# Rescheduling the weight-scale statistics, the constant-row copies and the first context projections across the scalar, vector and tensor engines

A Trainium2 kernel in raw Bass, reviewed for correctness before it was run.

## The reference

~~~python
import numpy as np
import jax
import jax.numpy as jnp
def _softmax(x, axis=-1):
    return jax.nn.softmax(x, axis=axis)
def _gelu(x):
    return jax.nn.gelu(x, approximate=True)
def _silu(x):
    return jax.nn.silu(x)
def _sigmoid(x):
    return jax.nn.sigmoid(x)
def _layernorm(x, axis=-1, eps=1e-05):
    m = jnp.mean(x, axis=axis, keepdims=True)
    v = jnp.var(x, axis=axis, keepdims=True)
    return (x - m) / jnp.sqrt(v + eps)
def _scatter_add(tgt, idx, src, axis=0):
    return tgt.at[idx].add(src)
def _segment_sum(src, seg, n):
    return jax.ops.segment_sum(src, seg, n)
kernel_name = 'mk_flamingo_gated_d1_seqx_r4_f62d6f'
def setup_inputs(seed: int=0):
    np.random.seed(seed)
    _w = jnp.asarray
    def _rec_inputs():
        import jax
        import jax.numpy as jnp
        _rk = jax.random.key(seed)
        x = 7.22e-05 + 1 * jax.random.normal(jax.random.fold_in(_rk, 1), (16, 100, 512), jnp.float32)
        _lenS = 100 - jax.random.randint(jax.random.fold_in(_rk, 7), (16,), 0, max(1, 100 // 4) + 1, jnp.int32)
        _lenS2 = 361 - jax.random.randint(jax.random.fold_in(_rk, 8), (16,), 0, max(1, 361 // 4) + 1, jnp.int32)
        _ctx_2048P = jax.random.normal(jax.random.fold_in(_rk, 11), (16, 16, 512), jnp.float32)
        _ctx_2048c = jax.random.dirichlet(jax.random.fold_in(_rk, 511), 0.3 * jnp.ones((16,), jnp.float32), (16, 361))
        _ctx_2048t = jnp.einsum('bsk,bkd->bsd', _ctx_2048c, _ctx_2048P)
        _ctx_2048t = _ctx_2048t * jax.lax.rsqrt(jnp.mean(jnp.square(_ctx_2048t)) + 1e-12) * 0.953939
        ctx_2048 = 4.13588e-05 + 0.999923 * (_ctx_2048t + 0.3 * jax.random.normal(jax.random.fold_in(_rk, 611), (16, 361, 512), jnp.float32))
        _validS = jnp.arange(100)[None, :] < _lenS[:, None]
        _validS2 = jnp.arange(361)[None, :] < _lenS2[:, None]
        _causal = jnp.tril(jnp.ones((100, 100), dtype=bool))
        mask_BxS2_bf1 = jnp.ones((16, 361), dtype=bool)
        _g = jax.random.normal(jax.random.fold_in(_rk, 9001), (2, 1), jnp.float32)
        _g = jnp.sign(_g) * jnp.maximum(jnp.abs(_g), 1.0) + (_g == 0) * 1.0
        g_xattn = _g[0]
        g_ffn = _g[1]
        return (x, ctx_2048, mask_BxS2_bf1, g_xattn, g_ffn)
    x, ctx_2048, mask_BxS2_bf1, g_xattn, g_ffn = _rec_inputs()
    def _L0_xattn_setup():
        import jax, jax.numpy as jnp
        import numpy as np
        import math
        D_MODEL = 512
        N_Q_HEADS = 16
        N_KV_HEADS = 4
        HEAD_DIM = D_MODEL // N_Q_HEADS
        B = 4
        S = 256
        def _alibi_slopes(num_heads):
            n = 2 ** int(math.floor(math.log2(num_heads)))
            m0 = 2.0 ** (-8.0 / n)
            return m0 ** jnp.arange(1, n + 1, dtype=jnp.float32)
        key = jax.random.key(seed)
        ks = jax.random.split(key, 8)
        xavier = lambda k, fi, fo: jax.random.normal(k, (fi, fo), jnp.float32) * math.sqrt(2.0 / (fi + fo))
        return {'query': jax.random.normal(ks[0], (B, S, D_MODEL), jnp.float32), 'key': jax.random.normal(ks[1], (B, S, D_MODEL), jnp.float32), 'value': jax.random.normal(ks[2], (B, S, D_MODEL), jnp.float32), 'mask': jnp.ones((B, S), dtype=bool), 'Wq': xavier(ks[3], D_MODEL, N_Q_HEADS * HEAD_DIM), 'Wk': xavier(ks[4], D_MODEL, N_KV_HEADS * HEAD_DIM), 'Wv': xavier(ks[5], D_MODEL, N_KV_HEADS * HEAD_DIM), 'Wo': xavier(ks[6], D_MODEL, D_MODEL)}
    _L0_xattn_all = _L0_xattn_setup()
    _L0_xattn_in = {k: v for k, v in _L0_xattn_all.items() if k in ('Wq', 'Wk', 'Wv', 'Wo')}
    del _L0_xattn_all
    def _L0_ffn_setup():
        import jax, jax.numpy as jnp
        import numpy as np
        EPS = 1e-05
        RMS_EPS = 1e-06
        def activation_quant(x, num_bits=8):
            qn = -2 ** (num_bits - 1)
            qp = 2 ** (num_bits - 1) - 1
            xf = x.astype(jnp.float32)
            s = qp / jnp.clip(jnp.max(jnp.abs(xf), axis=-1, keepdims=True), EPS, None)
            return (jnp.clip(jnp.round(xf * s), qn, qp) / s).astype(x.dtype)
        def weight_quant(w):
            wf = w.astype(jnp.float32)
            s = 1.0 / jnp.clip(jnp.mean(jnp.abs(wf)), EPS, None)
            return (jnp.clip(jnp.round(wf * s), -1.0, 1.0) / s).astype(w.dtype)
        def bit_linear(x, w):
            qx = x + jax.lax.stop_gradient(activation_quant(x) - x)
            qw = w + jax.lax.stop_gradient(weight_quant(w) - w)
            return jnp.einsum('bsh,oh->bso', qx, qw)
        def rms_norm(x, weight, eps=RMS_EPS):
            xf = x.astype(jnp.float32)
            var = jnp.mean(xf * xf, axis=-1, keepdims=True)
            return weight * (xf * jax.lax.rsqrt(var + eps)).astype(x.dtype)
        key = jax.random.key(seed)
        k1, k2, k3, k4 = jax.random.split(key, 4)
        B, S, H, I = (2, 512, 512, 2048)
        scale = 1.0 / np.sqrt(H)
        return {'x': jax.random.normal(k1, (B, S, H), dtype=jnp.float32), 'w_gate': jax.random.normal(k2, (I, H), dtype=jnp.float32) * scale, 'w_up': jax.random.normal(k3, (I, H), dtype=jnp.float32) * scale, 'w_down': jax.random.normal(k4, (H, I), dtype=jnp.float32) * (1.0 / np.sqrt(I)), 'ln_weight': jnp.ones((I,), dtype=jnp.float32)}
    _L0_ffn_all = _L0_ffn_setup()
    _L0_ffn_in = {k: v for k, v in _L0_ffn_all.items() if k in ('w_gate', 'w_up', 'w_down', 'ln_weight')}
    del _L0_ffn_all
    return {'x': x, 'ctx_2048': ctx_2048, 'mask_BxS2_bf1': mask_BxS2_bf1, 'g_xattn': g_xattn, 'g_ffn': g_ffn, 'L0_xattn_Wq': _L0_xattn_in['Wq'], 'L0_xattn_Wk': _L0_xattn_in['Wk'], 'L0_xattn_Wv': _L0_xattn_in['Wv'], 'L0_xattn_Wo': _L0_xattn_in['Wo'], 'L0_ffn_w_gate': _L0_ffn_in['w_gate'], 'L0_ffn_w_up': _L0_ffn_in['w_up'], 'L0_ffn_w_down': _L0_ffn_in['w_down'], 'L0_ffn_ln_weight': _L0_ffn_in['ln_weight']}
def reference(x, ctx_2048, mask_BxS2_bf1, g_xattn, g_ffn, L0_xattn_Wq, L0_xattn_Wk, L0_xattn_Wv, L0_xattn_Wo, L0_ffn_w_gate, L0_ffn_w_up, L0_ffn_w_down, L0_ffn_ln_weight):
    import jax
    import jax.numpy as jnp
    def _L0_xattn_ref(query, key, value, mask, Wq, Wk, Wv, Wo):
        import jax, jax.numpy as jnp
        import numpy as np
        import math
        D_MODEL = 512
        N_Q_HEADS = 16
        N_KV_HEADS = 4
        HEAD_DIM = D_MODEL // N_Q_HEADS
        B = 4
        S = 256
        def _alibi_slopes(num_heads):
            n = 2 ** int(math.floor(math.log2(num_heads)))
            m0 = 2.0 ** (-8.0 / n)
            return m0 ** jnp.arange(1, n + 1, dtype=jnp.float32)
        b, q_len, d = query.shape
        kv_len = key.shape[1]
        G = N_KV_HEADS
        Hpg = N_Q_HEADS // G
        dh = HEAD_DIM
        Q = (query @ Wq).reshape(b, q_len, G, Hpg, dh)
        K = (key @ Wk).reshape(b, kv_len, G, dh)
        V = (value @ Wv).reshape(b, kv_len, G, dh)
        Q = Q / math.sqrt(dh)
        scores = jnp.einsum('bqghd,bkgd->bghqk', Q, K)
        rel = jnp.arange(kv_len, dtype=jnp.float32)[None, :] - jnp.arange(q_len, dtype=jnp.float32)[:, None]
        m = _alibi_slopes(N_Q_HEADS).reshape(1, G, Hpg, 1, 1)
        scores = scores + m * rel[None, None, None]
        neg = jnp.finfo(scores.dtype).min
        scores = jnp.where(mask[:, None, None, None, :], scores, neg)
        w = jax.nn.softmax(scores, axis=-1)
        out = jnp.einsum('bghqk,bkgd->bqghd', w, V)
        out = out.reshape(b, q_len, G * Hpg * dh)
        return out @ Wo
    def _L0_ffn_ref(x, w_gate, w_up, w_down, ln_weight):
        import jax, jax.numpy as jnp
        import numpy as np
        EPS = 1e-05
        RMS_EPS = 1e-06
        def activation_quant(x, num_bits=8):
            qn = -2 ** (num_bits - 1)
            qp = 2 ** (num_bits - 1) - 1
            xf = x.astype(jnp.float32)
            s = qp / jnp.clip(jnp.max(jnp.abs(xf), axis=-1, keepdims=True), EPS, None)
            return (jnp.clip(jnp.round(xf * s), qn, qp) / s).astype(x.dtype)
        def weight_quant(w):
            wf = w.astype(jnp.float32)
            s = 1.0 / jnp.clip(jnp.mean(jnp.abs(wf)), EPS, None)
            return (jnp.clip(jnp.round(wf * s), -1.0, 1.0) / s).astype(w.dtype)
        def bit_linear(x, w):
            qx = x + jax.lax.stop_gradient(activation_quant(x) - x)
            qw = w + jax.lax.stop_gradient(weight_quant(w) - w)
            return jnp.einsum('bsh,oh->bso', qx, qw)
        def rms_norm(x, weight, eps=RMS_EPS):
            xf = x.astype(jnp.float32)
            var = jnp.mean(xf * xf, axis=-1, keepdims=True)
            return weight * (xf * jax.lax.rsqrt(var + eps)).astype(x.dtype)
        h = jax.nn.silu(bit_linear(x, w_gate)) * bit_linear(x, w_up)
        h = rms_norm(h, ln_weight)
        return bit_linear(h, w_down)
    x = x + jnp.tanh(g_xattn[0]) * _L0_xattn_ref(_layernorm(x, axis=-1), ctx_2048, ctx_2048, mask_BxS2_bf1, L0_xattn_Wq, L0_xattn_Wk, L0_xattn_Wv, L0_xattn_Wo)
    x = x + jnp.tanh(g_ffn[0]) * _L0_ffn_ref(_layernorm(x, axis=-1), L0_ffn_w_gate, L0_ffn_w_up, L0_ffn_w_down, L0_ffn_ln_weight)
    return x
_drawn_inputs = setup_inputs
def setup_inputs(seed=0):
    import zlib
    import numpy as np
    out = dict(_drawn_inputs(seed))
    spreads = {'L0_ffn_ln_weight': (1.0, 0.2)}
    factors = {}
    for name, (base, spread) in spreads.items():
        noise = np.random.default_rng([zlib.crc32(name.encode()), seed]).standard_normal(out[name].shape)
        drawn = base * np.exp(spread * noise) if base else spread * noise
        out[name] = jnp.asarray(drawn.astype(out[name].dtype))
    for name, factor in factors.items():
        out[name] = (out[name] * factor).astype(out[name].dtype)
    return out
~~~

## The kernel before

This version passed the check below.

Parts that the change does not touch are left out, as marked.

~~~python
from contextlib import ExitStack
import concourse.bass as bass
from concourse import mybir
F32 = mybir.dt.float32
F32R = mybir.dt.float32r
BF16 = mybir.dt.bfloat16
U8 = mybir.dt.uint8
ALU = mybir.AluOpType
ACT = mybir.ActivationFunctionType
AX_X = mybir.AxisListType.X
P = 128
B, SQ, D = 16, 100, 512
SK = 361
SKP = SK + 1
G, HPG, DH = 4, 4, 32
H = G * HPG
HQ = HPG * SQ
C = D // P
F = 2048
FC = F // P
NJ = F // 512
T = B * SQ
NT, TAIL = T // P, T % P
KT = 121
KT_AT = [0, 120, 240]
KT_USED = [120, 120, 121]
UNITS = len(KT_AT) * G
PAIRS = H // 2
ROWS_S = 3 * DH + 5
ROWS = ROWS_S + 2
XG = 4
WCH = 3 * C
QCH = 1024
QN = WCH * F // QCH
MASKED = float(2 ** 100)
ROUND = float(1.5 * 2 ** 23)
LN_EPS, Q_EPS, RMS_EPS = 1e-5, 1e-5, 1e-6
OLD_PAIRS = 3
NORMALISE_BEHIND = [4, 5, 6]
SUMS_BEHIND = [1, 3]
BEHIND = {0: [("s", 1)], 1: [("v", 2)], 2: [("s", 2)], 3: [("t", 0), ("t", 1)], 4: [("t", 2), ("t", 3), ("t", 4)], 5: [("t", 5), ("v", 0), ("t", 6)], 6: [("t", 7), ("s", 0), ("t", 8)], 7: [("t", 9), ("v", 1), ("t", 10),("t", 11)]}
UNITS_OLD = sum(kind == "t" for u in range(OLD_PAIRS) for kind, _ in BEHIND[u])
def flamingo_block(nc, x, ctx_t, mask, gates, wq, wk, wv, wo, w_ffn, ln_w, alibi_q, alibi_k, eye, out):
    base = (nc.sbuf_base + 31) // 32 * 32
    place = [base]
    def at(offset, name, shape, dt):
        return nc.alloc_sbuf_tensor_at(name, shape, dt, offset=offset)
    def size(shape, dt):
        n = 2 if dt == BF16 else 4
        for s in shape[1:]:
            n *= s
        return (n + 31) // 32 * 32
    def new(name, shape, dt):
        t = at(place[0], name, shape, dt)
        place[0] += size(shape, dt)
        return t
    def over(start, *specs):
        got = []
        for name, shape, dt in specs:
            got.append(at(start, name, shape, dt))
            start += size(shape, dt)
        return got, start
    ident = new("ident", [P, P], F32)
    small = new("small", [P, 224], F32)
    ones_keys = new("ones_keys", [P, DH], F32)
    ones_all = new("ones_all", [P, P], F32)
    r_w = place[0]
    w_q = new("w_q", [P, WCH, F], BF16)
    r_o = place[0]
    o_t = new("o_t", [P, HPG, T], F32)
    r_v = place[0]
    v_all = new("v_all", [KT, B, 3 * P], F32)
    r_c = place[0]
    ct = [new(f"ct{i}", [P, C, SKP], F32) for i in range(2)]
    cth0 = new("cth0", [P, C, SKP], F32R)
    ctl0 = new("ctl0", [P, C, SKP], F32R)
    khl = [new(f"khl{i}", [P, 2, SKP], F32R) for i in range(2)]
    wk_f = new("wk_f", [P, C, P], F32)
    wv_f = new("wv_f", [P, C, P], F32)
    wk_h = new("wk_h", [P, C, P], F32R)
    wk_l = new("wk_l", [P, C, P], F32R)
    r_i = place[0]
    quant_in = [new(f"quant_in{i}", [P, QCH], F32) for i in range(2)]
    r_a = place[0]
    qs = [new(f"qs{i}", [ROWS, G, HQ], F32R) for i in range(3)]
    ks = [new(f"ks{i}", [ROWS, G, SKP], F32R) for i in range(3)]
    v_slot = [new(f"v_slot{i}", [KT, 3 * P], F32) for i in range(3)]
    r_p = place[0]
    p_t = new("p_t", [KT, UNITS, HQ], F32)
    (cth1, ctl1), e = over(r_p, ("cth1", [P, C, SKP], F32R), ("ctl1", [P, C, SKP], F32R))
    cth, ctl = [cth0, cth1], [ctl0, ctl1]
    end_a = place[0]
# ... lines 93 to 118 left out
    (wo_f, wo_h, wo_l, lnw, oh, ol), e = over(
        r_c, ("wo_f", [P, HPG, D], F32), ("wo_h", [P, HPG, D], F32R), ("wo_l", [P, HPG, D], F32R),
        ("lnw", [P, F], F32), ("oh", [P, HPG, P], F32R), ("ol", [P, HPG, P], F32R))
    assert e <= r_i
    (xb0, xb1, x1_0, x1_1, xn, xq_f, xq, th0, th1, pp0, pp1), e = over(
# ... lines 124 to 143 left out
    w_abs = cols(WCH)
    w_sum, w_mean, w_scale = cols(3), cols(3), cols(3)
    f_bn, f_mv, f_ve, f_rstd = cols(6), cols(2), cols(1), cols(1)
    f_am, f_amc, f_inv, f_s, f_cx = cols(1), cols(1), cols(1), cols(1), cols(1)
# ... lines 148 to 152 left out
    q_scratch = nc.dram_tensor("q_scratch", [B, 2, P, HQ], F32, kind="Internal").ap()
    k_scratch = nc.dram_tensor("k_scratch", [B, 2, P, SKP], F32, kind="Internal").ap()
    m_scratch = nc.dram_tensor("m_scratch", [B, SK], F32, kind="Internal").ap()
# ... lines 156 to 158 left out
    with ctx:
        def psum(name, shape):
            return ctx.enter_context(nc.psum_tensor(name, shape, F32))
        def sem(name):
            return ctx.enter_context(nc.semaphore(name))
        bank = [psum(f"bank{i}", [P, 512]) for i in range(4)]
        wide = [psum(f"wide{i}", [P, 2, 512]) for i in range(2)]
        bank4 = [wide[0][:, 0, :], wide[0][:, 1, :], wide[1][:, 0, :], wide[1][:, 1, :]]
        pool_passed, dve_passed = sem("pool_passed"), sem("dve_passed")
        const_in = sem("const_in")
# ... lines 169 to 182 left out
        xh_ready, xl_ready = sem("xh_ready"), sem("xl_ready")
        q_done, qh_ready, ql_ready = sem("q_done"), sem("qh_ready"), sem("ql_ready")
        q_stored = [sem(f"q_stored{i}") for i in range(2)]
        abs_loaded = [sem(f"abs_loaded{i}") for i in range(2)]
        abs_done = sem("abs_done")
        wstat = sem("wstat")
        w_total = sem("w_total")
        w_scale_set = sem("w_scale_set")
        quant_loaded = [sem(f"quant_loaded{i}") for i in range(2)]
# ... lines 192 to 218 left out
        out_stored = [sem(f"out_stored{i}") for i in range(2)]
        def pairs_loop(eng, first, count, step):
            with eng.Fori(0, count // 2) as i:
                for j in range(2):
# ... lines 223 to 227 left out
        def ffn_steps(eng, step):
            step(0, 0, 0)
            pairs_loop(eng, 1, 8, step)
            for t, rows in ((9, (P, P, P)), (10, (P, P, TAIL)), (11, (P, TAIL, 0)), (12, (TAIL, 0, 0))):
                step(t, t % 2, t // 2, *rows)
        block = ctx.enter_context(nc.Block())
        @block.sync
        def _(sp):
# ... lines 236 to 253 left out
            def x_step(s, par, turn):
# ... lines 255 to 257 left out
                if s == 3:
                    sp.wait_ge(pads_set, 1)
                    load_ct(0, 0)
                    load_ct(1, 1)
                sp.wait_ge(qh_ready, (s + 1) * HPG)
                sp.wait_ge(ql_ready, (s + 1) * HPG)
                for k in range(XG):
                    sp.dma_start(q_scratch[bass.ds(s * XG + k, 1)].rearrange("o t p n -> p (o t) n"),
# ... lines 266 to 273 left out
            def store_k(b, par):
                sp.wait_ge(kh_ready, b + 1)
                sp.wait_ge(kl_ready, b + 1)
                sp.dma_start(k_scratch[bass.ds(b, 1)].rearrange("o t p n -> p (o t) n"), khl[par][:, :, :].bitcast(F32)).then_inc(k_stored[par], 16)
            def ctx_step(b, par, turn):
                load_ct(b + 2, par)
                store_k(b, par)
            pairs_loop(sp, 0, B - 2, ctx_step)
            def load_qk(b, slot):
                q, k, n = q_scratch[bass.ds(b, 1)], k_scratch[bass.ds(b, 1)], "o t (d g) n -> (o t d) g n"
# ... lines 284 to 306 left out
            def store_max(b, slot):
                sp.wait_ge(nm_ready, b + 1)
                for part in range(2):
                    sp.dma_start(qs[slot][ROWS_S + part:ROWS_S + part + 1, :, :].bitcast(F32).rearrange("p g (h q) -> p (g h) q", h=HPG),
                                 nm_t[H * part:H * part + H, :].bitcast(F32)).then_inc(nm_in, 16)
            def attention_step(b, slot, turn):
# ... lines 313 to 335 left out
            def ffn_step(t, par, turn):
                load_xb(t + 2, par)
                store_out(t, par)
            pairs_loop(sp, 0, 10, ffn_step)
            load_xb(12, 0, TAIL)
            store_out(10, 0)
# ... lines 342 to 346 left out
        def _(pool):
# ... lines 348 to 359 left out
            pool.wait_ge(w_scale_set, 1)
            pool.wait_ge(q_done, B // XG * HPG)
            for m in range(3):
                def quantise(n, par, turn):
# ... lines 364 to 383 left out
                if m < 2:
                    pairs_loop(pool, m * 8, 8, quantise)
                else:
                    pairs_loop(pool, 16, 6, quantise)
                    for n in (22, 23):
                        quantise(n, n % 2, n // 2)
# ... lines 390 to 401 left out
                    pool.wait_ge(h_done, t * NJ + (j + 1))
                    if j == 0 and not (isinstance(t, int) and t == 0):
                        pool.wait_ge(y_ready, t)
                    c = slice(512 * j, 512 * j + 512)
                    nc.gpsimd.tensor_tensor(z[0:rows, c], h2[0:rows, c], lnw[0:rows, c], ALU.mult).then_inc(z_done, 1)
            def rms(t, rows=P):
                pool.wait_ge(rms_var_set, t + 1)
                nc.gpsimd.tensor_tensor(f_r[0:rows], f_var[0:rows], minus_half[0:rows], ALU.pow).then_inc(rms_set, 1)
            def keep_x1(t, par, turn, rows=P):
                pool.wait_ge(x1_ready, t + 1)
                if not (isinstance(t, int) and t < 2):
                    pool.wait_ge(out_stored[par], turn * 16)
                passed()
                nc.gpsimd.tensor_copy(ob[par][0:rows, :], x1[par][0:rows, :]).then_inc(x1_kept, 1)
            def ffn_step(t, par, turn, rows=P, ahead=P, ahead2=P):
                weigh(t, (0, 1), rows)
                if ahead:
                    ln_rstd(t + 1, ahead)
                weigh(t, (2,), rows)
                weigh(t, (3,), rows)
                rms(t, rows)
                keep_x1(t, par, turn, rows)
                if ahead2:
                    o_low(t + 2, ahead2)
            o_low(0)
            ln_rstd(0)
            o_low(1)
            pool.wait_ge(lnw_in, 16)
            ffn_steps(pool, ffn_step)
        @block.scalar
        def _(act):
            def copy_high(dst, src, scale=1.0):
                return nc.scalar.activation(dst, src, ACT.Identity, scale=scale)
            def x_high(s):
                for c in range(C):
                    act.wait_ge(xt_done, s * C + (c + 1))
                    if c == 0 and s > 1:
                        act.wait_ge(q_done, (s - 1) * HPG)
                    copy_high(xh[s % 2][:, c, :], bank[c][:, 0:HQ]).then_inc(xh_ready, 1)
            def sum_abs(n):
                if 0 < n < WCH - 1:
                    act.wait_ge(abs_done, n)
                    act.dma_start(abs_in[(n + 1) % 2][:, :], w_ffn[n + 1]).then_inc(abs_loaded[(n + 1) % 2], 16)
                act.wait_ge(abs_loaded[n % 2], 16 * (n // 2 + 1))
                nc.scalar.activation(abs_in[n % 2][:, :], abs_in[n % 2][:, :], ACT.Abs,
                                     accum_out=w_abs[:, n:n + 1]).then_inc(abs_done, 1)
            def q_high(s):
                for h in range(HPG):
                    act.wait_ge(q_done, s * HPG + (h + 1))
                    if h == 0 and s > 1:
                        act.wait_ge(q_stored[s % 2], 16 * XG * (s // 2))
                    copy_high(qhl[s % 2][:, :, 0, h * SQ:(h + 1) * SQ], bank4[h][:, 0:HQ].rearrange("p (b q) -> p b q", b=XG),
                              scale=float(DH) ** -0.5).then_inc(qh_ready, 1)
                    if h < 3 and s < 3:
                        sum_abs(s * 3 + 3 + h)
            act.wait_ge(wq_in, 16)
            copy_high(wq_h[:, :, :], wq_f[:, :, :]).then_inc(wq_high, 1)
            x_high(0)
            for n in range(3):
                sum_abs(n)
            x_high(1)
            act.wait_ge(wkv_in, 32)
            copy_high(wk_h[:, :, :], wk_f[:, :, :]).then_inc(wk_high, 1)
            act.wait_ge(const_in, 80)
            nc.scalar.activation(gate_t, gate_in, ACT.Tanh).then_inc(gate_done, 1)
            for s in range(B // XG):
                q_high(s)
                if s + 2 < B // XG:
                    x_high(s + 2)
            def split_ctx(b, par, turn):
                act.wait_ge(ct_in[par], turn * 16 + 16)
                if not (isinstance(b, int) and b < 2):
                    act.wait_ge(k_done, b - 1)
                copy_high(cth[par][:, :, :], ct[par][:, :, :]).then_inc(cth_ready, 1)
            def ctx_step(b, par, turn, last=False):
                if not last:
                    split_ctx(b + 1, 1 - par, turn + par)
                act.wait_ge(v_done, b + 1)
                copy_high(v_all[:, bass.ds(b, 1), :].rearrange("p o n -> p (o n)"), bank[2 + par][0:KT, 0:3 * P]).then_inc(v_ready, 1)
                act.wait_ge(k_done, b + 1)
                if not (isinstance(b, int) and b < 2):
                    act.wait_ge(k_stored[par], turn * 16)
                copy_high(khl[par][:, 0, :], bank[par][:, 0:SKP]).then_inc(kh_ready, 1)
            act.wait_ge(pads_set, 1)
            split_ctx(0, 0, 0)
            act.wait_ge(q_done, B // XG * HPG)
            ctx_step(0, 0, 0)
            ctx_step(1, 1, 0)
            pairs_loop(act, 2, B - 4, ctx_step)
            ctx_step(B - 2, 0, B // 2 - 1)
            ctx_step(B - 1, 1, B // 2 - 1, last=True)
            def exps(b, units, first=False, among=()):
                for j in units:
                    act.wait_ge(st_done, b * UNITS + (j + 1))
                    if j % G == 0 and not first:
                        act.wait_ge(pv_done, b * 3 - (2 - j // G))
                    nc.scalar.activation(p_t[:, j, :], bank[j % 2][0:KT, 0:HQ], ACT.Exp).then_inc(exp_done, 1)
                    if j in among:
                        (log_sums, inverse_sums)[among.index(j)](b - 1)
            def turned_max(b, first=False):
                act.wait_ge(nm_turned, b + 1)
                if not first:
                    act.wait_ge(nm_in, b * 32)
                copy_high(nm_t[:, :], wide[1][0:2 * H, 0, 400:400 + SQ]).then_inc(nm_ready, 1)
            def keep_pv(b):
                act.wait_ge(pv_done, b * 3 + 3)
                if not (isinstance(b, int) and b == 0):
                    act.wait_ge(o_ready, b)
                nc.scalar.activation(sum_kept[:, :], bank[3][:, 0:HQ], ACT.Identity).then_inc(o_copied, 1)
                nc.scalar.activation(o_t[:, :, bass.ds(b * SQ, SQ)], bank[2][:, 0:HQ].rearrange("p (h q) -> p h q", h=HPG),
                                     ACT.Identity).then_inc(o_copied, 1)
            def log_sums(b):
# ... lines 514 to 532 left out
            late, early = range(UNITS - UNITS_OLD, UNITS), range(UNITS - UNITS_OLD)
            turned_max(0, first=True)
            exps(0, early, first=True)
            turned_max(1)
            exps(0, late, first=True)
            keep_pv(0)
            exps(1, early, among=SUMS_BEHIND)
# ... lines 540 to 596 left out
        def _(dve):
            nc.vector.memset(minus_half, -0.5)
            nc.vector.memset(minus_one, -1.0)
            nc.vector.memset(minus_round, -ROUND)
            nc.vector.memset(ones_all[:, :], 1.0)
            nc.vector.memset(ones_keys[:, :], 1.0).then_inc(consts_set, 1)
            nc.vector.memset(ct[0][:, :, SK:SKP], 0.0)
            nc.vector.memset(ct[1][:, :, SK:SKP], 0.0).then_inc(pads_set, 1)
            def stats_x(s, par):
                dve.wait_ge(x_in[par], 16 * (s // 2 + 1))
                for k in range(XG):
                    nc.vector.bn_stats(bn6[par][0:SQ, 6 * k:6 * k + 6], xt[par][:, k, :]).then_inc(bn_done, 1)
                for k in range(XG):
                    dve.wait_ge(bn_done, XG * s + k + 1)
                    nc.vector.bn_aggr(mv[par][0:SQ, 2 * k:2 * k + 2], bn6[par][0:SQ, 6 * k:6 * k + 6]).then_inc(mv_done, 1)
            def norm_x(s, par):
                dve.wait_ge(rstd_set, s + 1)
                for k in range(XG):
                    nc.vector.tensor_scalar(xt[par][:, k, :], xt[par][:, k, :], mv[par][0:SQ, 2 * k:2 * k + 1],
                                            rstd[par][0:SQ, k:k + 1], ALU.subtract, ALU.mult).then_inc(xn_ready, 1)
            def x_low(s):
                for c in range(C):
                    dve.wait_ge(xh_ready, s * C + c + 1)
                    nc.vector.tensor_tensor(xl[s % 2][:, c, :], bank[c][:, 0:HQ], xh[s % 2][:, c, :].bitcast(F32), ALU.subtract).then_inc(xl_ready, 1)
            def q_low(s):
                for h in range(HPG):
                    dve.wait_ge(qh_ready, s * HPG + h + 1)
                    nc.vector.scalar_tensor_tensor(
                        out=qhl[s % 2][:, :, 1, h * SQ:(h + 1) * SQ], in0=bank4[h][:, 0:HQ].rearrange("p (b q) -> p b q", b=XG),
                        scalar=float(DH) ** -0.5, in1=qhl[s % 2][:, :, 0, h * SQ:(h + 1) * SQ].bitcast(F32),
                        op0=ALU.mult, op1=ALU.subtract).then_inc(ql_ready, 1)
            def constant_rows():
                for i in range(3):
                    nc.vector.tensor_copy(qs[i][96:101, :, :], aq_f[96:101, :, :]).then_inc(alibi_set, 1)
                    nc.vector.tensor_copy(ks[i][96:103, :, :], ak_f[96:103, :, :]).then_inc(alibi_set, 1)
            stats_x(0, 0)
            norm_x(0, 0)
            dve.wait_ge(wq_high, 1)
            nc.vector.tensor_tensor(wq_l[:, :, :], wq_f[:, :, :], wq_h[:, :, :].bitcast(F32), ALU.subtract).then_inc(wq_low, 1)
            x_low(0)
            stats_x(1, 1)
            dve.wait_ge(const_in, 80)
            nc.vector.tensor_scalar(mask_r[:, :], mask_u[:, :], -1.0, MASKED, ALU.add, ALU.mult).then_inc(mask_set, 1)
            norm_x(1, 1)
            x_low(1)
            stats_x(2, 0)
            dve.wait_ge(wk_high, 1)
            nc.vector.tensor_tensor(wk_l[:, :, :], wk_f[:, :, :], wk_h[:, :, :].bitcast(F32), ALU.subtract).then_inc(wk_low, 1)
            norm_x(2, 0)
            q_low(0)
            x_low(2)
            stats_x(3, 1)
            norm_x(3, 1)
            q_low(1)
            x_low(3)
            q_low(2)
            q_low(3)
            constant_rows()
            dve.wait_ge(abs_done, WCH)
            nc.vector.tensor_reduce(w_sum, w_abs.rearrange("p (m c) -> p m c", m=3), AX_X, ALU.add).then_inc(wstat, 1)
            dve.wait_ge(w_total, 1)
            nc.vector.tensor_scalar(w_mean, bank4[0][:, 0:3], 1.0 / (D * F), Q_EPS, ALU.mult, ALU.max).then_inc(wstat, 1)
            dve.wait_ge(wstat, 2)
            nc.vector.reciprocal(w_scale, w_mean).then_inc(w_scale_set, 1)
            nc.vector.tensor_scalar(w_half_g, w_mean[:, 0:1], 0.5, None, ALU.mult).then_inc(wstat, 1)
            dve.wait_ge(wstat, 3)
            nc.vector.tensor_tensor(w_gu, w_half_g, w_mean[:, 1:2], ALU.mult).then_inc(wstat, 1)
            dve.wait_ge(gate_done, 1)
            nc.vector.tensor_scalar(w_dg, w_mean[:, 2:3], gate_t[:, 1:2], 1.0 / 127.0, ALU.mult, ALU.mult).then_inc(wstat, 1)
            def ctx_low(b, par):
                dve.wait_ge(cth_ready, b + 1)
                nc.vector.tensor_tensor(ctl[par][:, :, :], ct[par][:, :, :], cth[par][:, :, :].bitcast(F32), ALU.subtract).then_inc(ctl_ready, 1)
            def ctx_step(b, par, turn, last=False):
                if not last:
                    ctx_low(b + 1, 1 - par)
                dve.wait_ge(kh_ready, b + 1)
                nc.vector.tensor_tensor(khl[par][:, 1, :], bank[par][:, 0:SKP], khl[par][:, 0, :].bitcast(F32), ALU.subtract).then_inc(kl_ready, 1)
            ctx_low(0, 0)
            pairs_loop(dve, 0, B - 2, ctx_step)
            ctx_step(B - 2, 0, B // 2 - 1)
            ctx_step(B - 1, 1, B // 2 - 1, last=True)
            def maxima(b, among=()):
                for u in range(PAIRS):
                    dve.wait_ge(s_done, b * PAIRS + (u + 1))
                    nc.vector.tensor_reduce(row_max[:, 2 * u:2 * u + 2], wide[u % 2][0:SQ, :, 0:SK], AX_X, ALU.max).then_inc(s_maxed, 1)
                    if u in among:
                        normalise(b - 2, among.index(u))
            def split_max(b, first=False):
                dve.wait_ge(s_maxed, b * PAIRS + PAIRS)
                if not first:
                    dve.wait_ge(nm_turned, b)
                nc.vector.tensor_scalar(nm_q[:, 0:H], row_max[:, :], -1.0, None, ALU.mult).then_inc(nm_split, 1)
                dve.wait_ge(nm_split, b * 2 + 1)
                nc.vector.scalar_tensor_tensor(out=nm_q[:, H:2 * H], in0=row_max[:, :], scalar=-1.0,
                                               in1=nm_q[:, 0:H].bitcast(F32), op0=ALU.mult, op1=ALU.subtract).then_inc(nm_split, 1)
            def normalise(b, step):
                if step == 0:
                    dve.wait_ge(inv_ready, b + 1)
                    nc.vector.tensor_tensor(log_sum[:, :], sum_kept[:, :], inv_sum[:, :], ALU.mult).then_inc(newton_step, 1)
                elif step == 1:
                    dve.wait_ge(newton_step, b * 2 + 1)
                    nc.vector.scalar_tensor_tensor(out=log_sum[:, :], in0=log_sum[:, :], scalar=2.0, in1=inv_sum[:, :],
                                                   op0=ALU.subtract, op1=ALU.mult).then_inc(newton_step, 1)
                else:
                    dve.wait_ge(newton_step, b * 2 + 2)
                    o = o_t[:, :, bass.ds(b * SQ, SQ)]
                    nc.vector.scalar_tensor_tensor(out=o, in0=o, scalar=-1.0, in1=log_sum[:, :].rearrange("p (h q) -> p h q", h=HPG),
                                                   op0=ALU.mult, op1=ALU.mult).then_inc(o_ready, 1)
            maxima(0)
            split_max(0, first=True)
            dve.wait_ge(wo_high, 1)
            nc.vector.tensor_tensor(wo_l[:, :, :], wo_f[:, :, :], wo_h[:, :, :].bitcast(F32), ALU.subtract).then_inc(wo_low, 1)
            maxima(1)
            split_max(1)
            def attention_step(b):
                maxima(b, NORMALISE_BEHIND)
                split_max(b)
            with dve.Fori(2, B) as b:
                attention_step(b)
            def residual(t, par, turn, rows=P):
                r = slice(0, rows)
                dve.wait_ge(wo_done, t + 1)
                dve.wait_ge(xb_in[par], turn * 16 + 16)
                if not (isinstance(t, int) and t < 2):
                    dve.wait_ge(x1_kept, t - 1)
                product = wide[0][:, 0, :] if isinstance(t, int) and t == 0 else bank[0][:, :]
                nc.vector.scalar_tensor_tensor(out=x1[par][r, :], in0=product[r, :], scalar=gate_t[r, 0:1], in1=xb[par][r, :],
                                               op0=ALU.mult, op1=ALU.add).then_inc(x1_ready, 1)
            def x1_stats(t, par, rows=P):
                dve.wait_ge(x1_ready, t + 1)
                nc.vector.bn_stats(f_bn[0:rows], x1[par][0:rows, :]).then_inc(ln_step, 1)
            def x1_mean_var(t, rows=P):
# ... lines 729 to 735 left out
            def xn_largest(t, rows=P):
                r = slice(0, rows)
                dve.wait_ge(scale_step, t * 4 + 1)
                nc.vector.tensor_reduce(f_am[r], xn[r, :], AX_X, ALU.max, apply_absolute_value=True).then_inc(scale_step, 1)
            def xn_bounded(t, rows=P):
                r = slice(0, rows)
# ... lines 742 to 774 left out
            def largest(t, j, rows=P):
                r = slice(0, rows)
                dve.wait_ge(z_done, t * NJ + (j + 1))
                nc.vector.tensor_reduce(f_zmax[r, j:j + 1], z[r, 512 * j:512 * j + 512], AX_X, ALU.max,
                                        apply_absolute_value=True).then_inc(zmax_done, 1)
            def mean_square(t, par, rows=P):
                r = slice(0, rows)
# ... lines 782 to 846 left out
                if ahead:
                    silu_gate(t + 1, 0, ahead)
                    by_up(t + 1, 0, ahead)
            residual(0, 0, 0)
            x1_stats(0, 0)
            x1_mean_var(0)
            layer_norm(0, 0)
            xn_largest(0)
            xn_bounded(0)
            xn_scales(0, 0)
            round_xn(0)
            gate_up_factor(0, 0)
            for b in (B - 2, B - 1):
                for step in range(3):
                    normalise(b, step)
            silu_gate(0, 0)
            by_up(0, 0)
            ffn_steps(dve, ffn_step)
            second_sublayer(12, 0, TAIL)
        @block.tensor
        def _(pe):
            def three_pass(dst, pairs):
                last = len(pairs) * 3 - 1
                n = 0
                for (ah, al), (bh, bl) in pairs:
                    for a, b in ((ah, bh), (al, bh), (ah, bl)):
                        mm = nc.tensor.matmul(dst, a, b, start=(n == 0), stop=(n == last))
                        n += 1
                return mm
            def turn_x(s):
                for c in range(C):
                    for k in range(XG):
                        if c == 0:
                            pe.wait_ge(xn_ready, XG * s + k + 1)
                        if k == 0 and s > 0:
                            pe.wait_ge(xl_ready, C * (s - 1) + c + 1)
                        mm = nc.tensor.transpose(bank[c][:, k * SQ:(k + 1) * SQ], xt[s % 2][:, k, c * P:(c + 1) * P], ident[0:SQ, 0:SQ])
                    mm.then_inc(xt_done, 1)
            def project_q(s):
                pe.wait_ge(wq_low, 1)
                pe.wait_ge(xl_ready, C * (s + 1))
                for h in range(HPG):
                    if s > 0:
                        pe.wait_ge(ql_ready, HPG * (s - 1) + h + 1)
                    cs = slice(h * P, (h + 1) * P)
                    three_pass(bank4[h][:, 0:HQ], [((wq_h[:, c, cs], wq_l[:, c, cs]), (xh[s % 2][:, c, :], xl[s % 2][:, c, :]))
                                                   for c in range(C)]).then_inc(q_done, 1)
            pe.wait_ge(const_in, 80)
            turn_x(0)
            for s in range(B // XG):
                if s + 1 < B // XG:
                    turn_x(s + 1)
                project_q(s)
            pe.wait_ge(wstat, 1)
            pe.wait_ge(ql_ready, B // XG * HPG)
            nc.tensor.matmul(bank4[0][:, 0:3], ones_all[:, :], w_sum, start=True, stop=True).then_inc(w_total, 1)
            def ctx_step(b, par, turn):
                pe.wait_ge(ct_in[par], turn * 16 + 16)
                if not (isinstance(b, int) and b < 2):
                    pe.wait_ge(v_ready, b - 1)
                for kt, k0 in enumerate(KT_AT):
                    for c in range(C):
                        mm = nc.tensor.matmul(bank[2 + par][0:KT, kt * P:(kt + 1) * P], ct[par][:, c, k0:k0 + KT],
                                              wv_f[:, c, :], start=(c == 0), stop=(c == C - 1))
                mm.then_inc(v_done, 1)
                pe.wait_ge(ctl_ready, b + 1)
                if not (isinstance(b, int) and b < 2):
                    pe.wait_ge(kl_ready, b - 1)
                three_pass(bank[par][:, 0:SKP], [((wk_h[:, c, :], wk_l[:, c, :]), (cth[par][:, c, :], ctl[par][:, c, :]))
                                                 for c in range(C)]).then_inc(k_done, 1)
            pe.wait_ge(wk_low, 1)
            pe.wait_ge(pads_set, 1)
            ctx_step(0, 0, 0)
            ctx_step(1, 1, 0)
            pairs_loop(pe, 2, B - 2, ctx_step)
            pe.wait_ge(w_scale_set, 1)
            def scores(b, slot, turn, u, first):
                if u == 0:
                    pe.wait_ge(qk_in[slot], turn * 80 + 80)
                if not (first and u < 2):
                    pe.wait_ge(s_maxed, b * PAIRS + (u - 1))
                if u == 1 and not first:
                    pe.wait_ge(nm_ready, b)
                for k in range(2):
                    g, h = divmod(2 * u + k, HPG)
                    mm = nc.tensor.matmul(wide[u % 2][0:SQ, k, 0:SKP], qs[slot][0:ROWS_S, g, h * SQ:(h + 1) * SQ],
                                          ks[slot][0:ROWS_S, g, :], start=True, stop=True)
                mm.then_inc(s_done, 1)
            def scores_t(b, slot, j, first):
                kt, g = divmod(j, G)
                if j == 0:
                    pe.wait_ge(nm_in, b * 32 + 32)
                    if first:
                        pe.wait_ge(v_ready, B)
                        pe.wait_ge(kl_ready, B)
                if not (first and j < 2):
                    pe.wait_ge(exp_done, b * UNITS + (j - 1))
                nc.tensor.matmul(bank[j % 2][0:KT, 0:HQ], ks[slot][:, g, KT_AT[kt]:KT_AT[kt] + KT], qs[slot][:, g, :],
                                 start=True, stop=True).then_inc(st_done, 1)
            def values(b, slot, kt, turn, first):
                n = KT_USED[kt]
                pe.wait_ge(exp_done, b * UNITS + G * (kt + 1))
                if kt == 0:
                    pe.wait_ge(v_in[slot], turn * 16 + 16)
                    if not first:
                        pe.wait_ge(o_copied, b * 2)
                for g in range(G):
                    mm = nc.tensor.matmul(bank[2][32 * g:32 * g + 32, 0:HQ],
                                          v_slot[slot][0:n, kt * P + DH * g:kt * P + DH * (g + 1)],
                                          p_t[0:n, kt * G + g, :], start=(kt == 0), stop=(kt == 2), tile_position=(0, 32 * g))
                mm.then_inc(pv_value, 1)
            def sums(b, kt):
                n = KT_USED[kt]
                for g in range(G):
                    mm = nc.tensor.matmul(bank[3][32 * g:32 * g + 32, 0:HQ], ones_keys[0:n, :], p_t[0:n, kt * G + g, :],
                                          start=(kt == 0), stop=(kt == 2), tile_position=(0, 32 * g))
                mm.then_inc(pv_done, 1)
            def turn_maxima(b, first=False):
                pe.wait_ge(nm_split, b * 2 + 2)
                if not first:
                    pe.wait_ge(nm_ready, b)
                nc.tensor.transpose(wide[1][0:2 * H, 0, 400:400 + SQ], nm_q[:, :].bitcast(F32), ident[0:SQ, 0:SQ]).then_inc(nm_turned, 1)
            def behind(b, slot, turn, u):
                old = 2 if u < OLD_PAIRS else 1
                if isinstance(b, int) and not 0 <= b - old < B:
                    return
                first = isinstance(b, int) and b == old
# ... lines 974 to 991 left out
            def attention_out(t, rows=P):
# ... lines 993 to 999 left out
                three_pass(dst[0:rows, :], [((oh[:, h, 0:rows], ol[:, h, 0:rows]), (wo_h[:, h, :], wo_l[:, h, :]))
                                                for h in range(HPG)]).then_inc(wo_done, 1)
            def turn_xq(t, rows=P):
                pe.wait_ge(xq_rounded, t + 1)
# ... lines 1004 to 1008 left out
                for c in range(C):
                    mm = nc.tensor.transpose(dst[:, c * P:c * P + rows], xq_f[0:rows, c * P:(c + 1) * P], ident[0:rows, 0:rows])
                mm.then_inc(xq_turned, 1)
            def gate_up(t, blocks, rows=P):
                for j in blocks:
# ... lines 1014 to 1017 left out
                    for m in range(2):
                        for c in range(C):
                            mm = nc.tensor.matmul(wide[j % 2][0:rows, m, :], xq[:, c, 0:rows],
                                                  w_q[:, m * C + c, 512 * j:512 * j + 512], start=(c == 0), stop=(c == C - 1))
                    mm.then_inc(gu_done, 1)
            def turn_y(t, n, rows=P):
# ... lines 1024 to 1027 left out
                for k in range(4):
                    f0 = (4 * n + k) * P
                    mm = nc.tensor.transpose(bank[2 + (n + 1) % 2][:, k * P:k * P + rows], y[0:rows, f0:f0 + P], ident[0:rows, 0:rows])
                mm.then_inc(y_turned, 1)
            def down(t, n, rows=P):
# ... lines 1033 to 1035 left out
                for k in range(4 * n, 4 * n + 4):
                    mm = nc.tensor.matmul(bank[1][0:rows, :], yq[:, k, 0:rows], w_q[:, 2 * C + n, (k % 4) * D:(k % 4 + 1) * D],
                                          start=(k == 0), stop=(k == FC - 1))
                if n == 3:
# ... lines 1040 to 1081 left out
def kernel(x, ctx_2048, mask_BxS2_bf1, g_xattn, g_ffn, L0_xattn_Wq, L0_xattn_Wk, L0_xattn_Wv, L0_xattn_Wo,
# ... lines 1083 to 1087 left out
    def by_chunk(w):
        return np.asarray(w).reshape(-1, P, w.shape[-1]).transpose(1, 0, 2)
    wq = by_chunk(L0_xattn_Wq).reshape(P, C, G, HPG, DH).transpose(0, 1, 3, 4, 2).reshape(P, C, D)
    wo = np.asarray(L0_xattn_Wo).reshape(G, HPG, DH, D).transpose(0, 2, 1, 3).reshape(P, HPG, D)
    gate_up = [np.asarray(w).T.reshape(C, P, F) for w in (L0_ffn_w_gate, L0_ffn_w_up)]
    down = np.asarray(L0_ffn_w_down).T.reshape(C, C, P, D).transpose(0, 2, 1, 3).reshape(C, P, F)
# ... lines 1094 to 1105 left out
    args = {name: nc.dram_tensor(name, a.shape, mybir.dt.from_np(a.dtype), kind="ExternalInput").ap()
            for name, a in given.items()}
    out = nc.dram_tensor("out", (B, SQ, D), F32, kind="ExternalOutput").ap()
# ... lines 1109 to 1112 left out
~~~

## The change

The change aims to shorten the stall between the query projection and the context projection. The nine absolute-sum passes that run behind the query copies are spread later through `ABS_BEHIND`. The tensor engine starts the first context batch before it does the cross-partition total of the weight sums. The vector engine copies the constant ALiBi rows after two context batches instead of before the weight statistics, so that this copy is off the critical path.

~~~diff
--- before.py
+++ after.py
@@ -35,8 +35,9 @@
 MASKED = float(2 ** 100)
 ROUND = float(1.5 * 2 ** 23)
 LN_EPS, Q_EPS, RMS_EPS = 1e-5, 1e-5, 1e-6
 OLD_PAIRS = 3
+ABS_BEHIND = [(0, 0), (0, 1), (0, 2), (1, 0), (1, 1), (1, 2), (2, 1), (2, 3), (3, 2)]
 NORMALISE_BEHIND = [4, 5, 6]
 SUMS_BEHIND = [1, 3]
 BEHIND = {0: [("s", 1)], 1: [("v", 2)], 2: [("s", 2)], 3: [("t", 0), ("t", 1)], 4: [("t", 2), ("t", 3), ("t", 4)], 5: [("t", 5), ("v", 0), ("t", 6)], 6: [("t", 7), ("s", 0), ("t", 8)], 7: [("t", 9), ("v", 1), ("t", 10),("t", 11)]}
 UNITS_OLD = sum(kind == "t" for u in range(OLD_PAIRS) for kind, _ in BEHIND[u])
@@ -451,10 +452,10 @@
                     if h == 0 and s > 1:
                         act.wait_ge(q_stored[s % 2], 16 * XG * (s // 2))
                     copy_high(qhl[s % 2][:, :, 0, h * SQ:(h + 1) * SQ], bank4[h][:, 0:HQ].rearrange("p (b q) -> p b q", b=XG),
                               scale=float(DH) ** -0.5).then_inc(qh_ready, 1)
-                    if h < 3 and s < 3:
-                        sum_abs(s * 3 + 3 + h)
+                    if (s, h) in ABS_BEHIND:
+                        sum_abs(3 + ABS_BEHIND.index((s, h)))
             act.wait_ge(wq_in, 16)
             copy_high(wq_h[:, :, :], wq_f[:, :, :]).then_inc(wq_high, 1)
             x_high(0)
             for n in range(3):
@@ -650,9 +651,8 @@
             q_low(1)
             x_low(3)
             q_low(2)
             q_low(3)
-            constant_rows()
             dve.wait_ge(abs_done, WCH)
             nc.vector.tensor_reduce(w_sum, w_abs.rearrange("p (m c) -> p m c", m=3), AX_X, ALU.add).then_inc(wstat, 1)
             dve.wait_ge(w_total, 1)
             nc.vector.tensor_scalar(w_mean, bank4[0][:, 0:3], 1.0 / (D * F), Q_EPS, ALU.mult, ALU.max).then_inc(wstat, 1)
@@ -671,9 +671,12 @@
                     ctx_low(b + 1, 1 - par)
                 dve.wait_ge(kh_ready, b + 1)
                 nc.vector.tensor_tensor(khl[par][:, 1, :], bank[par][:, 0:SKP], khl[par][:, 0, :].bitcast(F32), ALU.subtract).then_inc(kl_ready, 1)
             ctx_low(0, 0)
-            pairs_loop(dve, 0, B - 2, ctx_step)
+            ctx_step(0, 0, 0)
+            ctx_step(1, 1, 0)
+            constant_rows()
+            pairs_loop(dve, 2, B - 4, ctx_step)
             ctx_step(B - 2, 0, B // 2 - 1)
             ctx_step(B - 1, 1, B // 2 - 1, last=True)
             def maxima(b, among=()):
                 for u in range(PAIRS):
@@ -896,11 +899,8 @@
             for s in range(B // XG):
                 if s + 1 < B // XG:
                     turn_x(s + 1)
                 project_q(s)
-            pe.wait_ge(wstat, 1)
-            pe.wait_ge(ql_ready, B // XG * HPG)
-            nc.tensor.matmul(bank4[0][:, 0:3], ones_all[:, :], w_sum, start=True, stop=True).then_inc(w_total, 1)
             def ctx_step(b, par, turn):
                 pe.wait_ge(ct_in[par], turn * 16 + 16)
                 if not (isinstance(b, int) and b < 2):
                     pe.wait_ge(v_ready, b - 1)
@@ -916,8 +916,11 @@
                                                  for c in range(C)]).then_inc(k_done, 1)
             pe.wait_ge(wk_low, 1)
             pe.wait_ge(pads_set, 1)
             ctx_step(0, 0, 0)
+            pe.wait_ge(wstat, 1)
+            pe.wait_ge(ql_ready, B // XG * HPG)
+            nc.tensor.matmul(bank4[0][:, 0:3], ones_all[:, :], w_sum, start=True, stop=True).then_inc(w_total, 1)
             ctx_step(1, 1, 0)
             pairs_loop(pe, 2, B - 2, ctx_step)
             pe.wait_ge(w_scale_set, 1)
             def scores(b, slot, turn, u, first):
~~~

## The check

The check is the build for the chip, then a run in the instruction-level simulator with its race detector on. The run must end, and the outputs must be finite and agree with the reference within bounds. The ways it can end:

A. it passes
B. a data race: two accesses to the same memory (SBUF, PSUM or DRAM) that nothing orders, a PSUM bank conflict among them
C. a semaphore race: a wait that different increments can meet, or an increment or clear that is not ordered with a wait and can change what the wait sees
D. deadlock or hang: instructions wait on each other for ever, whether the build finds the cycle, the simulator stops, or the run times out
E. NaN or inf turns up in an output or on the way
F. wrong values: finite, but they differ from the reference by more than the check allows
G. a read of memory that was never written or still holds another tile's data, or an access out of bounds
H. the build refuses the kernel: no space, an operand or instruction that the hardware rules do not allow, or a check of the builder such as low-precision accumulation
I. the chip stops the program with an error

## The review, before the run

**Order of the total matmul against the vector queue (highest risk).** The matmul that increments `w_total` now stands after `ctx_step(0, 0, 0)` on the tensor engine. That step has two halves.

- The V half waits for `ct_in[0]` at 16. The SP queue supplies this at `s == 3`, independently of the statistics.
- The K half opens with `pe.wait_ge(ctl_ready, b + 1)`, which is `ctl_ready >= 1` for b = 0.

The only increment of `ctl_ready` in the code shown is in the vector engine's `ctx_low`. Its first call is `ctx_low(0, 0)`. The vector queue after the change runs in this order:

1. `q_low(3)`
2. `dve.wait_ge(abs_done, WCH)`
3. the reduce into `w_sum`, which brings `wstat` to 1
4. `dve.wait_ge(w_total, 1)`
5. `w_mean`, `w_scale`, `w_half_g`, `w_gu`, `w_dg`
6. `ctx_low(0, 0)`

Only `constant_rows()` left this stretch. The wait on `w_total` was not moved, nor was `ctx_low(0, 0)` brought ahead of it. The hunk offsets confirm that the lines between are unchanged.

With real values, the tensor engine finishes the V matmuls, sets `v_done` to 1 and then needs `ctl_ready >= 1` while it is 0. The vector engine has set `wstat` to 1 and needs `w_total >= 1` while it is 0. The tensor engine would supply `w_total` only after the K half, and the vector engine would supply `ctl_ready` only after `w_total`. Both queues issue in program order, so neither can pass its wait.

The old order closed this: the total matmul came before `ctx_step(0, 0, 0)` and needed only `wstat >= 1` and `ql_ready >= 16`.

The other engines then stop behind the pair:

- The scalar engine copies `cth0` and `cth1`, drains V for b = 0 and then waits for `k_done >= 1`.
- The SP queue waits for `kh_ready >= 1` in `store_k`.
- The Pool engine waits for `w_scale_set`.

None of these supplies either missing increment.

**`ABS_BEHIND` counts.** Nine pairs give n = 3 to 11, after 0 to 2 from the earlier loop, so `abs_done` reaches `WCH` = 12. The pairs are in issue order, so `index` rises with the program. `sum_abs(n)` still waits for `abs_done >= n` before it reloads the other buffer, and for its own load count. The last pass falls after `qh_ready` for (3, 2), and `q_high(3)` needs nothing from the weight statistics. This part is safe by itself.

**PSUM for the moved matmul.** `bank4[0]` is `wide[0][:, 0, :]`. The context steps use `bank[0]` to `bank[3]`, so there is no shared bank. `ql_ready >= 16` covers the last readers of the query banks.

**Vector context loop.** `ctx_step(0)`, `ctx_step(1)`, `pairs_loop(dve, 2, B - 4, ...)` with 12 steps, then 14 and 15, make 16 steps. `ctl_ready` and `kl_ready` would both still reach 16. `turn` is unused in this step, and parity starts again at 0 for b = 2.

**`constant_rows`.** It still gives six increments of `alibi_set`. It writes rows 96 and up of `qs` and `ks`. The placement of `aq_f`, `ak_f` and `abs_in` is in lines left out, so an overlay by `cth1`/`ctl1` or by an early load cannot be excluded by reading. The vector engine never reaches the moved copies in any case.

**Shapes, dtypes, numerics.** No operand, shape or value changes; only order does.

The place that deserves the least trust is the tensor queue from `ctx_step(0, 0, 0)` to the `w_total` matmul, read against `dve.wait_ge(w_total, 1)`.

Chances: A 2%, B 2%, C 1%, D 93%, E 0.5%, F 0.5%, G 0.5%, H 0.5%, I 0%.

Forecast: D.

## The result

The version deadlocked.

~~~text
DeadlockException: Deadlock detected!
simulate(): machine quiescent with 42 timeline(s) still parked — deadlock:
  core 0 I-1059: parked on SemWait { wait: SyncWait { sync_type: semaphore, id: 147, ant_name: Some("k_done"), wait_mode: sem_ge_imm, wait_value: Some(1), wait_reg: None }, receive_overhead_ns: 8 }
  core 0 I-1061: parked on DeviceAcquire { device: Engine { engine: Activation, component: WAIT_STAGE }, role: OTHER, parts: DeviceParts { mask: 65535, mode: 0 } }
  core 0 I-1839: parked on SemWait { wait: SyncWait { sync_type: semaphore, id: 137, ant_name: Some("w_total"), wait_mode: sem_ge_imm, wait_value: Some(1), wait_reg: None }, receive_overhead_ns: 7 }
  core 0 I-1841: parked on DeviceAcquire { device: Engine { engine: DVE, component: WAIT_STAGE }, role: OTHER, parts: DeviceParts { mask: 65535, mode: 0 } }
  core 0 I-1842: parked on DeviceAcquire { device: Engine { engine: DVE, component: WAIT_STAGE }, role: OTHER, parts: DeviceParts { mask: 65535, mode: 0 } }
  core 0 I-1844: parked on DeviceAcquire { device: Engine { engine: DVE, component: WAIT_STAGE }, role: OTHER, parts: DeviceParts { mask: 65535, mode: 0 } }
  core 0 I-1846: parked on DeviceAcquire { device: Engine { engine: DVE, component: WAIT_STAGE }, role: OTHER, parts: DeviceParts { mask: 65535, mode: 0 } }
  core 0 I-1848: parked on DeviceAcquire { device: Engine { engine: DVE, component: WAIT_STAGE }, role: OTHER, parts: DeviceParts { mask: 65535, mode: 0 } }
  core 0 I-1850: parked on DeviceAcquire { device: Engine { engine: DVE, component: WAIT_STAGE }, role: OTHER, parts: DeviceParts { mask: 65535, mode: 0 } }
  core 0 I-1852: parked on DeviceAcquire { device: Engine { engine: DVE, component: WAIT_STAGE }, role: OTHER, parts: DeviceParts { mask: 65535, mode: 0 } }
  core 0 I-1854: parked on DeviceAcquire { device: Engine { engine: DVE, component: WAIT_STAGE }, role: OTHER, parts: DeviceParts { mask: 65535, mode: 0 } }
  core 0 I-1859: parked on DeviceAcquire { device: Engine { engine: DVE, component: ISSUE_QUEUE }, role: OTHER, parts: DeviceParts { mask: 65535, mode: 0 } }
  core 0 I-2988: parked on DeviceAcquire { device: Engine { engine: PE, component: WAIT_STAGE }, role: OTHER, parts: DeviceParts { mask: 65535, mode: 0 } }
  core 0 I-2988: parked on SemWait { wait: SyncWait { sync_type: semaphore, id: 146, ant_name: Some("ctl_ready"), wait_mode: sem_ge_imm, wait_value: Some(1), wait_reg: None }, receive_overhead_ns: 29 }
  core 0 I-2989: parked on DeviceAcquire { device: Engine { engine: PE, component: 
~~~

## The repair

A later version passed the same check. Against the failing version:

~~~diff
--- before.py
+++ after.py
@@ -648,37 +648,37 @@
             x_low(2)
             stats_x(3, 1)
             norm_x(3, 1)
             q_low(1)
             x_low(3)
             q_low(2)
             q_low(3)
             dve.wait_ge(abs_done, WCH)
             nc.vector.tensor_reduce(w_sum, w_abs.rearrange("p (m c) -> p m c", m=3), AX_X, ALU.add).then_inc(wstat, 1)
-            dve.wait_ge(w_total, 1)
-            nc.vector.tensor_scalar(w_mean, bank4[0][:, 0:3], 1.0 / (D * F), Q_EPS, ALU.mult, ALU.max).then_inc(wstat, 1)
-            dve.wait_ge(wstat, 2)
-            nc.vector.reciprocal(w_scale, w_mean).then_inc(w_scale_set, 1)
-            nc.vector.tensor_scalar(w_half_g, w_mean[:, 0:1], 0.5, None, ALU.mult).then_inc(wstat, 1)
-            dve.wait_ge(wstat, 3)
-            nc.vector.tensor_tensor(w_gu, w_half_g, w_mean[:, 1:2], ALU.mult).then_inc(wstat, 1)
-            dve.wait_ge(gate_done, 1)
-            nc.vector.tensor_scalar(w_dg, w_mean[:, 2:3], gate_t[:, 1:2], 1.0 / 127.0, ALU.mult, ALU.mult).then_inc(wstat, 1)
             def ctx_low(b, par):
                 dve.wait_ge(cth_ready, b + 1)
                 nc.vector.tensor_tensor(ctl[par][:, :, :], ct[par][:, :, :], cth[par][:, :, :].bitcast(F32), ALU.subtract).then_inc(ctl_ready, 1)
             def ctx_step(b, par, turn, last=False):
                 if not last:
                     ctx_low(b + 1, 1 - par)
                 dve.wait_ge(kh_ready, b + 1)
                 nc.vector.tensor_tensor(khl[par][:, 1, :], bank[par][:, 0:SKP], khl[par][:, 0, :].bitcast(F32), ALU.subtract).then_inc(kl_ready, 1)
             ctx_low(0, 0)
             ctx_step(0, 0, 0)
+            dve.wait_ge(w_total, 1)
+            nc.vector.tensor_scalar(w_mean, bank4[0][:, 0:3], 1.0 / (D * F), Q_EPS, ALU.mult, ALU.max).then_inc(wstat, 1)
+            dve.wait_ge(wstat, 2)
+            nc.vector.reciprocal(w_scale, w_mean).then_inc(w_scale_set, 1)
+            nc.vector.tensor_scalar(w_half_g, w_mean[:, 0:1], 0.5, None, ALU.mult).then_inc(wstat, 1)
+            dve.wait_ge(wstat, 3)
+            nc.vector.tensor_tensor(w_gu, w_half_g, w_mean[:, 1:2], ALU.mult).then_inc(wstat, 1)
+            dve.wait_ge(gate_done, 1)
+            nc.vector.tensor_scalar(w_dg, w_mean[:, 2:3], gate_t[:, 1:2], 1.0 / 127.0, ALU.mult, ALU.mult).then_inc(wstat, 1)
             ctx_step(1, 1, 0)
             constant_rows()
             pairs_loop(dve, 2, B - 4, ctx_step)
             ctx_step(B - 2, 0, B // 2 - 1)
             ctx_step(B - 1, 1, B // 2 - 1, last=True)
             def maxima(b, among=()):
                 for u in range(PAIRS):
                     dve.wait_ge(s_done, b * PAIRS + (u + 1))
                     nc.vector.tensor_reduce(row_max[:, 2 * u:2 * u + 2], wide[u % 2][0:SQ, :, 0:SK], AX_X, ALU.max).then_inc(s_maxed, 1)
~~~

## Which parts matter

Each of these was run through the same check:

- only the part of the repair at lines 657 to 665 (from `dve.wait_ge(w_total, 1)`) of the failing version: deadlocked, as before
- only the part of the repair at lines 676 to 676 (from `ctx_step(1, 1, 0)`) of the failing version: deadlocked, as before

## Why

**The fault.** The change moved three tensor-queue lines, ending in the matmul with `.then_inc(w_total, 1)`, from before the context steps to just after `ctx_step(0, 0, 0)`. On the vector queue, `dve.wait_ge(w_total, 1)` stayed ahead of `ctx_low(0, 0)`. Each queue then held its half of an exchange behind a wait for the other half.

**Code order.**

- Tensor queue: the V matmuls of batch 0 with `v_done`, then `pe.wait_ge(ctl_ready, b + 1)` with b = 0, then the K matmuls with `k_done`, then `pe.wait_ge(wstat, 1)`, then the matmul that raises `w_total`.
- Vector queue: the reduce into `w_sum` that raises `wstat` to 1, then `dve.wait_ge(w_total, 1)`, then the scale arithmetic, then `ctx_low(0, 0)`, the first call that raises `ctl_ready`.

The tensor engine waits for `ctl_ready` to reach 1, and that increment stands after the vector engine's wait. The vector engine waits for `w_total` to reach 1, and that increment stands after the tensor engine's wait. Neither queue passes its own wait, so the cycle closes on the first batch whatever the timing.

**The message.** The tool prints I-2988 parked on `ctl_ready` with value 1 and I-1839 parked on `w_total` with value 1. These are the two sides of the cycle. I-1059, parked on `k_done` with value 1, is the scalar engine in its `ctx_step(0, 0, 0)`. It has passed its wait for `v_done`, so the V half ran and the K half did not. It is a bystander, as are the other instructions shown parked on the `WAIT_STAGE` or `ISSUE_QUEUE` of a stopped engine.

**The repair.** The nine lines from `dve.wait_ge(w_total, 1)` to the `w_dg` operation move to after the vector engine's `ctx_step(0, 0, 0)`. The order is then:

1. `ctx_low(0, 0)` raises `ctl_ready` to 1 and the tensor engine finishes K of batch 0.
2. The scalar engine drains it and raises `kh_ready` to 1. The vector engine has meanwhile called `ctx_low(1, 1)` and now finishes its step.
3. After its K matmuls, without waiting for step 2, the tensor engine finds `wstat` at 1, runs the total and raises `w_total`. The vector engine takes the statistics from there once its step is done.

This removes the cycle itself; no wait is weakened or dropped.

**The parts.** Both halves of the move are needed. With the deletion alone the run still deadlocked. By reading, `w_scale_set` then has no increment in the code shown, and `pe.wait_ge(w_scale_set, 1)` cannot pass. With the insertion alone it also deadlocked, because the first wait on `w_total` is still ahead of `ctx_low(0, 0)`. The reports of these two runs are not printed, so where each one stopped is read from the code.

`ABS_BEHIND`, the move of `constant_rows()` and the new bounds of the vector context loop remain in the version that passed. They have nothing to do with the fault.

**Not settled.** Moving only `ctx_low(0, 0)` ahead of the wait, or putting the total matmul back before `ctx_step(0, 0, 0)`, would also break the cycle by reading. No run of either is shown. The report is cut off, so where the SP and Pool queues stood is not shown.

## On a chip

The kernel would hang on a chip too: both queues wait for increments that stand behind the other's wait. This rests on the code's order and on the Trainium skill, "Debugging Trainium Hangs", which lists an unsatisfiable set of semaphore waits as a cause of a kernel hang and says that such a run ends at the execution timeout. No chip run is shown.

## The review in hindsight

The review was right in both letter and cause. The step that decided it was to write out the vector queue from `q_low(3)` to `ctx_low(0, 0)` and to note that "Only `constant_rows()` left this stretch". It set that list against the wait inside the K half of the tensor engine's `ctx_step`. The tool later named the same two semaphores with the same value, 1, and `k_done` for the scalar engine as the review predicted.

It also cleared `ABS_BEHIND` and the loop counts correctly, and both stayed in the version that passed. The moved copies, for which it could not exclude an overlay, stayed there too.

The list of engines stopped behind the pair went further than the code shown. It put the SP queue at `kh_ready >= 1` in `store_k`, but the SP `ctx_step` calls `load_ct(b + 2, par)` first, and the body of that helper is left out, so the queue could stop there. The Pool's position has the same limit, since lines before its wait on `w_scale_set` are left out. The printed report reaches neither, and the forecast did not depend on them.

## What to carry to other kernels

When a producer moves later in one engine's queue, list every wait it now stands behind, including those inside a helper such as `ctx_step`. For each, find the engine that raises the semaphore and check that its increment does not stand, directly or through a further engine, after a wait on the moved producer. Where it does, the order has to change again, for example by moving the waiting block as well. Here the repair took the consumer block out of its old place and put it in the new one, and either half of that edit alone still deadlocked.
